# A change to a kernel

A Trainium2 kernel in Tile. Each change is traced through the code before it is run; then its result is given, and at the end why.

## The inputs

From the reference program:

~~~python
kernel_name = 'mk_seq_postln_d1_jaxref_r4_a786d5'
_drawn_inputs = setup_inputs
def setup_inputs(seed: int=0):
    np.random.seed(seed)
    _w = jnp.asarray
    def _L0_attn_setup():
        import jax, jax.numpy as jnp
        import numpy as np
        B, N, E, H = (2, 512, 256, 16)
        D = E // H
        LN_EPS = 1e-05
        key = jax.random.key(seed)
        k1, k2 = jax.random.split(key)
        x = jax.random.normal(k1, (B, N, E), dtype=jnp.float32)
        gamma = jnp.ones((E,), dtype=jnp.float32)
        beta = jnp.zeros((E,), dtype=jnp.float32)
        w_qkv = jax.random.normal(k2, (3 * E, E), dtype=jnp.float32) * E ** (-0.5)
        return {'x': x, 'gamma': gamma, 'beta': beta, 'w_qkv': w_qkv}
    _L0_attn_in = _L0_attn_setup()
    def _L0_ffn_setup():
        import jax, jax.numpy as jnp
        import numpy as np
        D_IN, D_HID = (256, 1024)
        def _ternary(key, shape):
            return jax.random.randint(key, shape, -1, 2).astype(jnp.float32)
        def _tlin(x, w, s):
            return jnp.einsum('bsi,oi->bso', x, w) * s
        key = jax.random.key(seed)
        ks = jax.random.split(key, 12)
        inv = lambda fan: 1.0 / np.sqrt(fan).astype(np.float32)
        return {'x': jax.random.normal(ks[0], (4, 512, D_IN), dtype=jnp.float32), 'w1_w': _ternary(ks[1], (D_HID, D_IN)), 'w1_s': jax.random.uniform(ks[2], (D_HID,), dtype=jnp.float32) * inv(D_IN), 'w2_w': _ternary(ks[3], (D_HID, D_IN)), 'w2_s': jax.random.uniform(ks[4], (D_HID,), dtype=jnp.float32) * inv(D_IN), 'h1_w': _ternary(ks[5], (D_HID, D_HID)), 'h1_s': jax.random.uniform(ks[6], (D_HID,), dtype=jnp.float32) * inv(D_HID), 'h2_w': _ternary(ks[7], (D_HID, D_HID)), 'h2_s': jax.random.uniform(ks[8], (D_HID,), dtype=jnp.float32) * inv(D_HID), 'w3_w': _ternary(ks[9], (D_IN, D_HID)), 'w3_s': jax.random.uniform(ks[10], (D_IN,), dtype=jnp.float32) * inv(D_HID)}
    _L0_ffn_in = _L0_ffn_setup()
    _d = {'L0_attn_x': _L0_attn_in['x'], 'L0_attn_gamma': _L0_attn_in['gamma'], 'L0_attn_beta': _L0_attn_in['beta'], 'L0_attn_w_qkv': _L0_attn_in['w_qkv'], 'L0_ffn_w1_w': _L0_ffn_in['w1_w'], 'L0_ffn_w1_s': _L0_ffn_in['w1_s'], 'L0_ffn_w2_w': _L0_ffn_in['w2_w'], 'L0_ffn_w2_s': _L0_ffn_in['w2_s'], 'L0_ffn_h1_w': _L0_ffn_in['h1_w'], 'L0_ffn_h1_s': _L0_ffn_in['h1_s'], 'L0_ffn_h2_w': _L0_ffn_in['h2_w'], 'L0_ffn_h2_s': _L0_ffn_in['h2_s'], 'L0_ffn_w3_w': _L0_ffn_in['w3_w'], 'L0_ffn_w3_s': _L0_ffn_in['w3_s']}
    _x0 = _d['L0_attn_x']
    _d['L0_attn_x'] = jax.random.normal(jax.random.fold_in(jax.random.key(seed), 1), (1, 4096, 256), dtype=_x0.dtype)
    del _x0
    return _d
def setup_inputs(seed=0):
    import zlib
    import numpy as np
    out = dict(_drawn_inputs(seed))
    spreads = {'L0_attn_gamma': (1.0, 0.2), 'L0_attn_beta': (0.0, 0.1)}
    factors = {'L0_ffn_w1_w': 8.0,
     'L0_ffn_w1_s': 8.0,
     'L0_ffn_w2_w': 8.0,
     'L0_ffn_w2_s': 8.0,
     'L0_ffn_h1_w': 8.0,
     'L0_ffn_h1_s': 8.0,
     'L0_ffn_h2_w': 8.0,
     'L0_ffn_h2_s': 8.0,
     'L0_ffn_w3_w': 8.0,
     'L0_ffn_w3_s': 8.0}
    for name, (base, spread) in spreads.items():
        noise = np.random.default_rng([zlib.crc32(name.encode()), seed]).standard_normal(out[name].shape)
        drawn = base * np.exp(spread * noise) if base else spread * noise
        out[name] = jnp.asarray(drawn.astype(out[name].dtype))
    for name, factor in factors.items():
        out[name] = (out[name] * factor).astype(out[name].dtype)
    return out
~~~

## The kernel

This version passes the check below. Parts that the changes do not touch are left out, as marked.

~~~python
from contextlib import ExitStack, contextmanager
import concourse.bass as bass
import concourse.tile as tile
from concourse import mybir
from concourse.masks import make_identity
F32 = mybir.dt.float32
FR = mybir.dt.float32r
AF = mybir.ActivationFunctionType
ALU = mybir.AluOpType
AX = mybir.AxisListType
PSUM = bass.MemoryType.PSUM
DRAM = bass.MemoryType.DRAM
N, E, H, D = 4096, 256, 16, 16
HID = 1024
HALF = 512
# ... lines 16 to 21 stand in the diff
QB = 4
EXTRA = 5.0
HOLD = 5
# ... lines 25 to 32 stand in the diff
TRANSPOSE = 0.14
BLOCK = 84.0
NEG = -3e38
WEIGHTS = (("w1T", 2, HID), ("w2T", 2, HID), ("h1T", 8, HID), ("h2T", 8, HID), ("w3T", 8, E))
def tokens(ap):
    return ap.rearrange("(t p) e -> p t e", p=P)
class Layer:
    def __init__(self, tc, a):
        self.tc, self.nc, self.a = tc, tc.nc, a
# ... lines 42 to 51 stand in the diff
        block = self.nc.cur_bb.bb
        start = len(block.instructions)
        yield
        last = {}
        for i in block.instructions[start:]:
            if i.engine in engines:
                if i.engine in last:
                    self.after(i, last[i.engine])
                last[i.engine] = i.name
    def chain(self, key):
        inst = self.nc.cur_bb.bb.instructions[-1]
# ... lines 63 to 68 stand in the diff
            dram = self.pool(ctx, "dram", space=DRAM)
            cst = self.pool(ctx, "cst")
            self.small = self.pool(ctx, "small", 4)
            self.qaug = [dram.tile([H, 48, B], F32, name=f"qaug{b}") for b in range(NB)]
            self.kaug = [dram.tile([H, KR, B], F32, name=f"kaug{b}") for b in range(NB)]
            self.vaug = [dram.tile([NQ, P, 4, 4, D + 1], F32, name=f"vaug{b}") for b in range(NB)]
            self.attn = [dram.tile([B, E], F32, name=f"attn{b}") for b in range(NB)]
            self.ident = cst.tile([P, P], F32, name="ident")
            make_identity(nc, self.ident)
            self.mhalf = cst.tile([P, 4], F32, name="mhalf")
            nc.gpsimd.memset(self.mhalf, -0.5)
            self.wbad = cst.tile([P, 22], F32, name="wbad")
            self.wseq = (
                [("glu", g, 0) for g in range(4)]
                + [(n, g, k) for n in ("h1T", "h2T") for g in range(4) for k in range(2)]
                + [("w3T", 0, k) for k in range(2)]
            )
            self.sc = {}
            for n in ("w1_s", "w2_s", "h1_s", "h2_s"):
                self.sc[n] = cst.tile([P, 8], F32, name=n)
            self.w1_half = cst.tile([P, 8], F32, name="w1_half")
            self.s3 = cst.tile([P, E], F32, name="s3")
            with ExitStack() as fctx, self.in_order(mybir.EngineType.PE):
                self.layer(fctx)
            bad = self.verdict(cst)
            with tc.If(bad > 0), ExitStack() as gctx:
                self.general(gctx)
    def scales(self):
        for n, t in self.sc.items():
            self.nc.sync.dma_start(t, self.a[n].rearrange("(c p) -> p c", p=P))
        self.nc.gpsimd.tensor_scalar(self.w1_half, self.sc["w1_s"], 0.5, None, ALU.mult)
        s3 = self.a["w3_s"].rearrange("(o f) -> o f", o=1)
        self.nc.sync.dma_start(self.s3, s3.broadcast_to([P, E]))
    def layernorm(self, dst, src):
        nc, small = self.nc, self.small
        mv = small.tile([P, 4, 2], F32, name="mv")
        for t in range(4):
            st = small.tile([P, 6], F32, name="st")
            nc.vector.bn_stats(st, src[:, t])
            nc.vector.bn_aggr(mv[:, t], st)
        ve = small.tile([P, 4], F32, name="ve")
        nc.gpsimd.tensor_scalar(ve, mv[:, :, 1], EPS, None, ALU.add)
        rs = small.tile([P, 4], F32, name="rs")
        nc.gpsimd.tensor_tensor(rs, ve, self.mhalf, ALU.pow)
        mr = small.tile([P, 4], F32, name="mr")
        nc.vector.scalar_tensor_tensor(mr, mv[:, :, 0], -1.0, rs, ALU.mult, ALU.mult)
# ... lines 115 to 121 stand in the diff
            xb = wk.tile([P, 4, E], F32, name="xb")
            nc.sync.dma_start(xb, tokens(a["x"][b * B : (b + 1) * B]))
            self.layernorm(xb, xb)
            return xb
# ... lines 126 to 132 stand in the diff
                    xn[:, c], tp, AF.Identity, bias=bet[:, c : c + 1], scale=gam[:, c : c + 1]
                )
                yield 4 * TRANSPOSE, True
            xh = wk.tile([P, 2, B], FR, name="xh")
            nc.vector.tensor_copy(xh, xn)
            xl = wk.tile([P, 2, B], FR, name="xl")
            nc.vector.tensor_tensor(xl, xn, xh.bitcast(F32), ALU.subtract)
            parts[b] = xh, xl
        w = one.tile([P, 2, 3 * E], F32, name="wqkv")
# ... lines 142 to 146 left out
        parts = {}
        with self.tc.high_priority():
            xb = norm(0)
            yield from front(0, xb)
        xb = norm(1)
        wh = one.tile([P, 2, 3 * E], FR, name="wh")
        nc.vector.tensor_copy(wh, w)
        wl = one.tile([P, 2, 3 * E], FR, name="wl")
        nc.vector.tensor_tensor(wl, w, wh.bitcast(F32), ALU.subtract)
        ones = one.tile([32, B], F32, name="ones")
        nc.gpsimd.memset(ones, 1.0)
        vst = [one.tile([P, NQ, 4, 4, D + 1], F32, name=f"vst{i}") for i in range(2)]
        for v in vst:
            nc.gpsimd.memset(v, 1.0)
        for b in range(NB):
# ... lines 162 to 173 stand in the diff
                nc.vector.tensor_tensor(kl, kp, kh.bitcast(F32), ALU.subtract)
                for g, i in enumerate(order):
                    for T in range(2):
# ... lines 177 to 183 stand in the diff
                        yield from front(b + 1, xb)
# ... lines 185 to 203 stand in the diff
        ctx = actx
        one = self.pool(ctx, "a1")
        small = self.pool(ctx, "as", 3)
        mk = self.pool(ctx, "mk", 2)
        sk = self.pool(ctx, "sk", 2)
# ... lines 209 to 215 stand in the diff
        self.tail = False
        self.ahead = 0.0
        finished = set()
        queue = list(ORDER[:-1])
        slots = [None] * SLOTS
        turn = 0
        project = self.projections(pctx)
        def piece():
            nonlocal project, turn
            if project:
                for x in project:
                    return x
                project = None
                pctx.close()
                self.feed_pools(fctx)
            for _ in range(SLOTS):
                if not slots[turn] and queue and queue[0] in finished:
                    slots[turn] = self.feed(queue.pop(0), turn)
                if slots[turn]:
# ... lines 235 to 261 stand in the diff
        tri = one.tile([P, P], FR, name="tri")
        nc.vector.tensor_copy(tri, tri_f)
        opsum = ps.tile([P, B], F32, name="opsum")
        nc.vector.memset(opsum, 0.0)
        self.scales()
        steps = [(qb, qd) for qb in ORDER for qd in range(NQ)]
        order = {
            "m": [(qb, qd, kb) for qb, qd in steps for kb in range(qb + 1)],
            "s": [(qb, qd, kb) for qb, qd in steps for kb in [qb] + list(range(qb))],
        }
        loaded, tiles = {"m": 0, "s": 0}, {}
        def fetch(kind, key):
            seq = order[kind]
            j = seq.index(key)
            while loaded[kind] < min(j + 2, len(seq)) and seq[loaded[kind]][2] <= self.projected:
                qb, qd, kb = nxt = seq[loaded[kind]]
                kt = (mk if kind == "m" else sk).tile([P, 2, B], FR, name=kind + "k")
# ... lines 279 to 285 stand in the diff
                    vt = sk.tile([P, 4, 4, D + 1], F32, name="vk")
                    nc.sync.dma_start(
                        vt.rearrange("p t h d -> p (t h d)"), self.vaug[kb][qd].rearrange("p t h d -> p (t h d)")
                    )
                tiles[kind, nxt] = kt, vt
                loaded[kind] += 1
# ... lines 292 to 302 stand in the diff
            for kb in range(qb + 1):
                kt, _ = fetch("m", (qb, qd, kb))
# ... lines 305 to 366 stand in the diff
            for j in range(4):
                nc.tensor.matmul(
                    opsum[32 * j : 32 * j + D + 1, lo:], vt[:, t, j], pt[j // 2][:, j % 2, lo:],
                    start=first, stop=last,
                )
            if not last:
                return
# ... lines 374 to 380 stand in the diff
                rl = small.tile([P, 4, 4], F32, name="rl")
                nc.vector.reciprocal(rl, trv[:, :, :, D])
                ao = wk.tile([P, 4, 4, D], F32, name="ao")
                nc.vector.tensor_tensor(ao, trv[:, :, :, 0:D], rl.unsqueeze(3).to_broadcast([P, 4, 4, D]), ALU.mult)
                nc.sync.dma_start(
                    tokens(self.attn[qb][:, qd * 64 : (qd + 1) * 64]), ao.rearrange("p t j d -> p t (j d)")
# ... lines 387 to 412 stand in the diff
                extra = min(EXTRA, 0.8 * size[i])
                lead = size[i] + extra
                yield False
# ... lines 416 to 483 stand in the diff
        for _ in self.feed(ORDER[-1], 0):
            pass
    def feed_pools(self, ctx):
        self.fw = [self.pool(ctx, f"fw{i}", 3, side="right") for i in range(SLOTS)]
        self.fa = self.pool(ctx, "fa", 4, side="right")
        self.fk = self.pool(ctx, "fk", side="right")
        self.ft = self.pool(ctx, "ft", 2, side="right")
        self.wtiles = [[], []]
    def weights(self, slot, n):
        while len(self.wtiles[slot]) < min(n, len(self.wseq)):
            wt = self.fw[slot].tile([P, 4, 256], FR, name="wt")
            for dst, src in self.sources(len(self.wtiles[slot]), wt):
                self.nc.gpsimd.dma_start(dst, src)
            self.wtiles[slot].append(wt)
        return self.wtiles[slot]
    def start(self, b, slot):
        nc, fk = self.nc, self.fk
        x1 = fk.tile([P, 4, E], F32, name=f"x1{slot}")
        nc.sync.dma_start(x1, tokens(self.a["x"][b * B : (b + 1) * B]))
        at = fk.tile([P, 4, E], F32, name="at")
        nc.sync.dma_start(at, tokens(self.attn[b]))
        nc.gpsimd.tensor_tensor(at, x1, at, ALU.add)
        self.layernorm(x1, at)
        return x1
    def sources(self, j, wt):
        n, g, k = self.wseq[j]
        cols = slice(256 * g, 256 * (g + 1))
        view = lambda name: self.a[name].rearrange("(k p) c -> p k c", p=P)
        if n == "glu":
            return [(wt[:, 2 * i : 2 * i + 2], view(("w1T", "w2T")[i])[:, :, cols]) for i in range(2)]
        return [(wt, view(n)[:, 4 * k : 4 * k + 4, cols])]
    def inspect(self, j, wt):
        nc = self.nc
        raw = self.traw.tile([P, 4, 256], F32, name="raw")
        for dst, src in self.sources(j, raw):
            nc.sync.dma_start(dst, src)
        nc.vector.scalar_tensor_tensor(
            raw, raw, 1.0, wt.bitcast(F32), ALU.mult, ALU.not_equal, accum_out=self.wbad[:, j : j + 1]
        )
# ... lines 523 to 532 stand in the diff
        def pause(n):
            until = self.clock + n
            while self.clock < until and not self.tail:
                yield None, True
        def split(src, hi, lo):
            eng = nc.vector if self.tail else nc.gpsimd
            eng.tensor_copy(hi, src)
            eng.tensor_tensor(lo, src, hi.bitcast(F32), ALU.subtract)
        def pair(pool=None):
# ... lines 542 to 611 stand in the diff
                    self.chain("table")
                self.hold = HOLD
                self.ahead += HOLD / 2
                h = [pair(), pair()]
# ... lines 616 to 639 stand in the diff
        nc.gpsimd.tensor_tensor(ys, ys, x1, ALU.add)
        self.layernorm(ys, ys)
        nc.sync.dma_start(tokens(a["out"][b * B : (b + 1) * B]), ys)
    def general(self, ctx):
        nc, a, sc = self.nc, self.a, self.sc
        fk = self.fk = self.pool(ctx, "fkg")
        fw = self.pool(ctx, "fwg")
        hp = self.pool(ctx, "hpg", 16)
        tmp = self.pool(ctx, "tmpg", 3)
        ps = self.pool(ctx, "fpsg", 8, space=PSUM)
        w = []
        for name, kc, cols in WEIGHTS:
            w.append(fw.tile([P, kc, cols], F32, name=name))
            nc.sync.dma_start(w[-1], a[name].rearrange("(k p) c -> p k c", p=P))
        w1, w2, h1, h2, w3 = w
        bank = lambda: ps.tile([P, B], F32, name="bank")
        def product(wt, c, parts):
            out = bank()
            for k, v in enumerate(parts):
                nc.tensor.matmul(out, wt[:, k, c * P : (c + 1) * P], v, start=k == 0, stop=k == len(parts) - 1)
            return out
        for b in range(NB):
            x1 = self.start(b, 0)
            xt = fk.tile([P, 2, B], F32, name="xt")
            for c in range(2):
                tp = bank()
# ... lines 666 to 670 left out
            for c in range(8):
# ... lines 672 to 674 left out
                h.append(hp.tile([P, B], F32, name="h"))
                nc.vector.scalar_tensor_tensor(h[-1], s2, sc["w2_s"][:, c : c + 1], g, ALU.mult, ALU.mult)
            for wt, sn in ((h1, "h1_s"), (h2, "h2_s")):
                parts, h = h, []
                for c in range(8):
                    s = product(wt, c, parts)
                    h.append(hp.tile([P, B], F32, name="h"))
                    nc.scalar.activation(h[-1], s, AF.Gelu, scale=sc[sn][:, c : c + 1])
            ys = fk.tile([P, 4, E], F32, name="ys")
            for u in range(2):
                yp = bank().rearrange("p (t e) -> p t e", e=E)
# ... lines 686 to 695 left out
    def verdict(self, cst):
        nc = self.nc
        with ExitStack() as ctx:
            ps = self.pool(ctx, "vps", space=PSUM)
            bad = cst.tile([P, 1], F32, name="bad")
            nc.vector.tensor_reduce(bad, self.wbad, AX.X, ALU.add)
            one = cst.tile([P, 1], F32, name="one")
# ... lines 703 to 710 left out
def kernel(**inputs):
# ... lines 712 to 727 left out
    aps = {
        k[:-3]: nc.dram_tensor(k, v.shape, mybir.dt.from_np(v.dtype), kind="ExternalInput").ap()
        for k, v in arrays.items()
    }
    aps["out"] = nc.dram_tensor("out", (N, E), F32, kind="ExternalOutput").ap()
# ... lines 733 to 736 left out
~~~

## The check

Each version is built for the chip and then run in the instruction-level simulator with its race detector on. The run must end, and the outputs must be finite and agree with the reference within bounds. A version can fail by a data race, a semaphore race, a deadlock, NaN or inf, wrong values, a read of memory that it has not written, or a refusal by the build. The simulator fills memory that was never written with NaN and refuses most reads of bytes that still belong to an earlier tile. Tile gives a tile its slot at its first write; tiles of one tag take their slots in the order in which the code first writes them, while other ready work may be reordered; a deadlock over slots is found when the kernel is built.

## Change 1, to the kernel above

~~~diff
--- before.py
+++ after.py
@@ -16,6 +16,7 @@
 EPS = 1e-5
 P = 128
 B = 512
+KH = P // 2
 NB = N // B
 NQ = H // 4
 KR = 50
@@ -25,8 +26,9 @@
 BACK = 0.06
 PB = 7
 SLOTS = 2
-ROW = 3
-EARLY = 2.0
+LAG = 3
+MOST = 4
+SLACK = 2.0
 ORDER = (0, 1, 3, 4, 5, 6, 7, 2)
 FIRST = 2
 MM = 0.233
@@ -42,10 +44,9 @@
         self.last = {}
     def pool(self, ctx, name, bufs=1, **kw):
         return ctx.enter_context(self.tc.tile_pool(name=name, bufs=bufs, reuse_waits="tile", **kw))
-    def after(self, inst, name):
+    def after(self, inst, name, kind=mybir.DependencyClass.NoSync):
         self.tc.add_manual_dep(
-            inst, name, mybir.DependencyInfo(mybir.DependencyClass.NoSync, mybir.DependencyReason.DATA),
-            reason="in order",
+            inst, name, mybir.DependencyInfo(kind, mybir.DependencyReason.DATA), reason="in order"
         )
     @contextmanager
     def in_order(self, *engines):
@@ -63,6 +64,42 @@
         if key in self.last:
             self.after(inst, self.last[key])
         self.last[key] = inst.name
+    def duo(self):
+        return self.ps.tile([P, 2, B], F32, name="f", tag="f", bufs=4 if self.plain else 1)
+    def single(self):
+        if self.plain:
+            return self.duo()[:, 0]
+        return self.ps.tile([P, B], F32, name="s", tag="s", bufs=5)
+    def free(self):
+        while self.clock < self.taken and not self.plain:
+            yield None, True
+    def products2(self, outs, ops, cost):
+        n = len(ops[0])
+        if self.plain:
+            for out, op in zip(outs, ops):
+                for j, (w, x) in enumerate(op):
+                    self.nc.tensor.matmul(out, w, x, start=j == 0, stop=j == n - 1)
+                    if j % 8 == 7 or j == n - 1:
+                        yield cost * (j % 8 + 1), j == n - 1
+            return
+        for turn in range(2):
+            self.midway = turn == 1
+            while turn and self.apart < 2:
+                yield None, True
+            for j in range(n):
+                for e in range(2):
+                    rows = slice(P // 2 * e, P // 2 * (e + 1))
+                    w, x = ops[e ^ turn][j]
+                    self.nc.tensor.matmul(
+                        outs[e ^ turn], w[rows], x[rows], start=turn == j == 0, stop=turn == 1 and j == n - 1
+                    )
+                    inst = self.nc.cur_bb.bb.instructions[-1]
+                    if turn and not j and not e:
+                        self.after(inst, last, mybir.DependencyClass.Sync)
+                    last = inst.name
+                self.apart = 0
+                self.midway = turn == 0 or j < n - 1
+                yield cost, j == n - 1
     def run(self):
         tc, nc, a = self.tc, self.nc, self.a
         with ExitStack() as ctx:
@@ -115,7 +152,7 @@
         for t in range(4):
             nc.scalar.activation(dst[:, t], src[:, t], AF.Identity, bias=mr[:, t : t + 1], scale=rs[:, t : t + 1])
     def projections(self, ctx):
-        nc, a, ps = self.nc, self.a, self.ps
+        nc, a = self.nc, self.a
         one = self.pool(ctx, "p1", side="right")
         wk = self.pool(ctx, "pw", 2, side="right")
         def norm(b):
@@ -126,7 +163,7 @@
         def front(b, xb):
             xn = wk.tile([P, 2, B], F32, name="xn", bufs=1)
             for c in range(2):
-                tp = ps.tile([P, B], F32, name="m", tag="m")
+                tp = self.single()
                 for t in range(4):
                     nc.tensor.transpose(tp[:, t * P : (t + 1) * P], xb[:, t, c * P : (c + 1) * P], self.ident)
                 nc.scalar.activation(
@@ -162,12 +199,14 @@
             xh, xl = parts.pop(b)
             prods = [(wh, xh, c) for c in range(2)] + [(wl, xh, c) for c in range(2)] + [(wh, xl, c) for c in range(2)]
             for off, dst, order in ((E, self.kaug, (0, 0, 1)), (0, self.qaug, (0, 1, 0))):
-                kp = ps.tile([P, 2, B], F32, name="s", tag="s", bufs=3)
-                for T in range(2):
-                    for n, (wp, xp, c) in enumerate(prods):
-                        nc.tensor.matmul(
-                            kp[:, T], wp[:, c, off + T * P : off + (T + 1) * P], xp[:, c], start=n == 0, stop=n == 5
-                        )
+                yield from self.free()
+                kp = self.duo()
+                yield from self.products2(
+                    [kp[:, T] for T in range(2)],
+                    [[(wp[:, c, off + T * P : off + (T + 1) * P], xp[:, c]) for wp, xp, c in prods] for T in range(2)],
+                    MM,
+                )
+                self.taken = self.clock + 4
                 kh = wk.tile([P, 2, B], FR, name="kh")
                 nc.scalar.copy(kh, kp)
                 kl = wk.tile([P, 2, B], FR, name="kl")
@@ -177,7 +216,6 @@
                         (nc.scalar if b == 0 and i == 0 else nc.sync).dma_start(
                             dst[b][8 * T : 8 * T + 8, 16 * g : 16 * g + 16, :], (kh, kl)[i][:, T].bitcast(F32)
                         )
-                yield 12 * MM, True
                 if dst is self.kaug:
                     nc.sync.dma_start(self.kaug[b][:, 48:KR, :], ones)
                     if b + 1 < NB:
@@ -185,19 +223,23 @@
                         if b + 2 < NB:
                             xb = norm(b + 2)
             v = vst[b % 2]
-            vps = ps.tile([P, 4, E], F32, name="s", tag="s", bufs=3)
-            for t in range(4):
-                for n, (wp, xp, c) in enumerate(prods):
-                    nc.tensor.matmul(
-                        vps[:, t], xp[:, c, t * P : (t + 1) * P], wp[:, c, 2 * E :], start=n == 0, stop=n == 5
-                    )
+            yield from self.free()
+            vps = self.duo().rearrange("p u (t e) -> p (u t) e", e=E)
+            for t in range(2):
+                yield from self.products2(
+                    [vps[:, u] for u in (t, t + 2)],
+                    [[(xp[:, c, u * P : (u + 1) * P], wp[:, c, 2 * E :]) for wp, xp, c in prods] for u in (t, t + 2)],
+                    MM / 2,
+                )
+            self.taken = self.clock + 3
             for t in range(4):
                 nc.scalar.copy(v[:, :, t, :, 0:D], vps[:, t].rearrange("p (q h d) -> p q h d", q=NQ, d=D))
             nc.sync.dma_start(
                 self.vaug[b].rearrange("q p t h d -> p q (t h d)"), v.rearrange("p q t h d -> p q (t h d)")
             )
             self.projected = b
-            yield 12 * MM, True
+            if self.plain:
+                yield 0.0, True
     def layer(self, ctx):
         nc = self.nc
         actx, pctx, fctx = ExitStack(), ExitStack(), ctx
@@ -209,7 +251,12 @@
         qp = self.pool(ctx, "qp", QB)
         pp = self.pool(ctx, "pp", PB)
         wk = self.pool(ctx, "aw", 2)
-        ps = self.ps = self.pool(ctx, "aps", space=PSUM)
+        sctx = ExitStack()
+        self.ps = self.pool(sctx, "sps", space=PSUM)
+        self.plain = True
+        self.apart = 0
+        self.midway = False
+        self.taken = 0
         self.projected = -1
         self.clock = 0
         self.hold = 0
@@ -235,27 +282,29 @@
                     x = next(slots[turn], None)
                     if x is None:
                         slots[turn] = None
-                    elif x[0] is not None:
+                    elif x[0] is not None or self.midway:
                         return x
                 turn = (turn + 1) % SLOTS
             return None, True
         while self.projected < FIRST - 1:
             piece()
-        half = P // 2
+        sctx.close()
+        ps = self.ps = self.pool(ctx, "aps", space=PSUM)
+        self.plain = False
         pick_f = wk.tile([P, 2, P], F32, name="ao")
         nc.gpsimd.memset(pick_f, 0.0)
         tri_f = wk.tile([P, P], F32, name="ao")
         nc.gpsimd.memset(tri_f, NEG)
         for e in range(2):
-            rows = slice(half * e, half * (e + 1))
+            rows = slice(KH * e, KH * (e + 1))
             for i in range(2):
                 nc.vector.tensor_copy(
-                    pick_f[rows, i, half * i : half * (i + 1)], self.ident[rows, half * e : half * (e + 1)]
+                    pick_f[rows, i, KH * i : KH * (i + 1)], self.ident[rows, KH * e : KH * (e + 1)]
                 )
-            nc.gpsimd.memset(tri_f[rows, 0:half], 0.0)
+            nc.gpsimd.memset(tri_f[rows, 0:KH], 0.0)
             nc.gpsimd.affine_select(
-                out=tri_f[rows, 0:half], in_=tri_f[rows, 0:half], compare_op=ALU.is_ge, fill=NEG, base=0,
-                pattern=[[-1, half]], channel_multiplier=1,
+                out=tri_f[rows, 0:KH], in_=tri_f[rows, 0:KH], compare_op=ALU.is_ge, fill=NEG, base=0,
+                pattern=[[-1, KH]], channel_multiplier=1,
             )
         pick = one.tile([P, 2, P], FR, name="pick")
         nc.vector.tensor_copy(pick, pick_f)
@@ -279,7 +328,7 @@
                 for e in range(2):
                     hs = slice(4 * qd + e, 4 * qd + 4, 2)
                     nc.sync.dma_start(
-                        kt[half * e : half * e + KR].bitcast(F32), self.kaug[kb][hs].rearrange("r p t -> p r t")
+                        kt[KH * e : KH * e + KR].bitcast(F32), self.kaug[kb][hs].rearrange("r p t -> p r t")
                     )
                 vt = None
                 if kind == "s":
@@ -292,11 +341,12 @@
             return tiles[kind, key]
         qtile = {}
         def row_max(qb, qd):
+            nonlocal wa
             qt = qtile[qb, qd] = qp.tile([P, 2, B], FR, name="qt")
             for e in range(2):
                 hs = slice(4 * qd + e, 4 * qd + 4, 2)
                 nc.sync.dma_start(
-                    qt[half * e : half * e + 48].bitcast(F32), self.qaug[qb][hs].rearrange("r p t -> p r t")
+                    qt[KH * e : KH * e + 48].bitcast(F32), self.qaug[qb][hs].rearrange("r p t -> p r t")
                 )
             mp = small.tile([P, 2, 2, 4, NB], F32, name="mp")
             nc.gpsimd.memset(mp, NEG)
@@ -305,62 +355,62 @@
                 for t in range(4):
                     k1 = (t + 1) * P if kb == qb else B
                     for r in range(2):
-                        m = ps.tile([P, 2, B], F32, name="s", tag="s", bufs=3)
-                        for e in range(2):
-                            rows = slice(half * e, half * e + 48)
-                            nc.tensor.matmul(
-                                m[:, e, :k1], qt[rows, r, t * P : (t + 1) * P], kt[rows, r, :k1],
-                                start=True, stop=kb != qb,
-                            )
-                        for i in range(2 if kb == qb else 0):
-                            for e in range(2):
-                                rows = slice(half * e, half * (e + 1))
-                                nc.tensor.matmul(
-                                    m[:, e, k1 - P + half * i : k1], pick[rows, i], tri[rows, : P - half * i],
-                                    start=False, stop=i == 1,
-                                )
-                        nc.vector.tensor_reduce(mp[:, r, :, t, kb], m[:, :, :k1], AX.X, ALU.max)
-                        yield k1 / (2 * B)
+                        def half(e, kb=kb, kt=kt, t=t, k1=k1, r=r):
+                            m = self.single()
+                            rows = slice(KH * e, KH * e + 48)
+                            whole = slice(KH * e, KH * (e + 1))
+                            todo = [(m[:, :k1], qt[rows, r, t * P : (t + 1) * P], kt[rows, r, :k1])]
+                            if kb == qb:
+                                todo += [(m[:, k1 - P + KH * i : k1], pick[whole, i], tri[whole, : P - KH * i]) for i in range(2)]
+                            return todo, lambda: nc.vector.tensor_reduce(mp[:, r, e, t, kb : kb + 1], m[:, :k1], AX.X, ALU.max)
+                        yield half
+                        wa += k1 / (2 * B)
             mx = small.tile([P, 2, 2, 4], F32, name="mx")
             nc.vector.tensor_reduce(mx.rearrange("p e r t -> p r e t"), mp, AX.X, ALU.max)
             def rows():
-                tr = ps.tile([P, 2, B], F32, name="s", tag="s", bufs=3)[:, 0]
+                tr = self.single()
                 nc.tensor.transpose(tr[:16, :P], mx.rearrange("p e r t -> p (e r t)"), self.ident)
-                nm = small.tile([16, P], F32, name="nm")
+                nm = small.tile([16, P], F32, name="nm", bufs=2)
                 nc.scalar.mul(nm, tr[:16, :P], -1.0)
-                hl = small.tile([16, 2, P], FR, name="hl")
+                hl = small.tile([16, 2, P], FR, name="hl", bufs=2)
                 nc.scalar.mul(hl[:, 0], tr[:16, :P], -1.0)
                 nc.vector.tensor_tensor(hl[:, 1], nm, hl[:, 0].bitcast(F32), ALU.subtract)
                 for e in range(2):
                     for g in range(2):
-                        r0 = half * e + 48 + g
+                        r0 = KH * e + 48 + g
                         nc.sync.dma_start(
                             qt[r0 : r0 + 1].bitcast(F32).rearrange("o r (t q) -> o (r t) q", q=P),
                             hl[8 * e : 8 * e + 8, g].bitcast(F32),
                         )
-            late.append([2, rows])
-        def scores(qb, qd, kb, t):
+            late.append([self.clock + 5, rows])
+        def scores(qb, qd, kb, t, *ends_of):
             qt = qtile[qb, qd]
             kt, _ = fetch("s", (qb, qd, kb))
             lo = t * P if kb == qb else 0
-            pt = []
+            pt, done = [], []
             for r in range(2):
-                s = ps.tile([P, 2, B], F32, name="s", tag="s", bufs=3)
-                for e in range(2):
-                    rows = slice(half * e, half * e + KR)
-                    nc.tensor.matmul(
-                        s[:, e, lo:], kt[rows, r, t * P : (t + 1) * P], qt[rows, r, lo:], start=True, stop=True
-                    )
                 p = pp.tile([P, 2, B], F32, name="p")
-                nc.scalar.activation(p[:, :, lo:], s[:, :, lo:], AF.Exp, scale=0.25)
-                self.chain("table")
-                if kb == qb:
-                    nc.gpsimd.affine_select(
-                        out=p[:, :, lo : lo + P], in_=p[:, :, lo : lo + P], compare_op=ALU.is_ge,
-                        fill=0.0, base=0, pattern=[[0, 2], [1, P]], channel_multiplier=-1,
-                    )
                 pt.append(p)
-                yield pt
+                def half(e, r=r, p=p):
+                    s = self.single()
+                    rows = slice(KH * e, KH * e + KR)
+                    def finish():
+                        nonlocal left
+                        nc.scalar.activation(p[:, e, lo:], s[:, lo:], AF.Exp, scale=0.25)
+                        self.chain("table")
+                        done.append(e)
+                        if len(done) % 2:
+                            return
+                        if kb == qb:
+                            nc.gpsimd.affine_select(
+                                out=p[:, :, lo : lo + P], in_=p[:, :, lo : lo + P], compare_op=ALU.is_ge,
+                                fill=0.0, base=0, pattern=[[0, 2], [1, P]], channel_multiplier=-1,
+                            )
+                        if len(done) == 4:
+                            left -= 1
+                            pending.append((self.clock, qb, qd, kb, t, *ends_of, pt))
+                    return [(s[:, lo:], kt[rows, r, t * P : (t + 1) * P], qt[rows, r, lo:])], finish
+                yield half
         def product(qb, qd, kb, t, first, last, pt):
             lo = t * P if kb == qb else 0
             _, vt = tiles["s", (qb, qd, kb)]
@@ -374,7 +424,7 @@
             osb = wk.tile([P, B], F32, name="osb", bufs=1)
             nc.scalar.copy(osb, opsum)
             def divide():
-                tr = ps.tile([P, 2, B], F32, name="s", tag="s", bufs=3)[:, 0]
+                tr = self.single()
                 for t in range(4):
                     nc.tensor.transpose(tr[:, t * P : (t + 1) * P], osb[:, t * P : (t + 1) * P], self.ident)
                 trv = tr.rearrange("p (t j c) -> p t j c", j=4, c=32)
@@ -387,26 +437,27 @@
                 )
                 if qd == NQ - 1:
                     finished.add(qb)
-            late.append([2, divide])
+            late.append([self.clock + 6, divide])
         late = []
         begun, now, wa, wb = 0, 0, 0.0, 0.0
         size = [4 * qb + 2.5 for qb, _ in steps]
         left = sum(4 * (qb + 1) for qb, _ in steps)
+        ends = 4 * (steps[-1][0] + 1) * NQ
         whole = left - sum(4 * (qb + 1) for qb, _ in steps[: NQ * FIRST])
         self.done = 0.0
         lead = 0.0
         pending = []
         def ahead():
-            nonlocal begun, wa
+            nonlocal begun
             for s in steps:
                 while self.projected < s[0]:
-                    piece()
-                for w in row_max(*s):
-                    wa += w
-                    yield
+                    if piece()[0] is None:
+                        self.clock += 1
+                        apart()
+                yield from row_max(*s)
                 begun += 1
         def behind():
-            nonlocal now, wb, lead, left
+            nonlocal now, wb, lead
             for i, (qb, qd) in enumerate(steps):
                 now = i
                 grow = size[i + 1] - size[i] if i + 1 < len(steps) else 0
@@ -416,68 +467,99 @@
                 units = [(kb, t) for kb in [qb] + list(range(qb)) for t in range(4)]
                 for n, u in enumerate(units):
                     lead = size[i] + grow * n / len(units) + extra
-                    for pt in scores(qb, qd, *u):
+                    for half in scores(qb, qd, *u, n == 0, n + 1 == len(units)):
+                        yield half
                         wb += (4 - u[1]) / 8 if u[0] == qb else 0.5
                         self.ahead = max(0.0, self.ahead - BACK)
-                        if len(pt) == 2:
-                            left -= 1
-                            pending.append((self.clock, qb, qd, *u, n == 0, n + 1 == len(units), pt))
-                        yield True
         def products(n):
             for _ in range(n):
                 _, *x = pending.pop(0)
                 product(*x)
                 if x[5]:
                     break
-        def other():
+        def apart():
+            for e, m in enumerate([self.single(), self.single()]):
+                whole = slice(KH * e, KH * (e + 1))
+                nc.tensor.matmul(m[:, :P], pick[whole, 0], tri[whole], start=True, stop=True)
+            self.apart += 1
+        def slot(*halves):
+            jobs = [h(e) for e, h in enumerate(halves)]
+            for n in range(max(len(todo) for todo, _ in jobs)):
+                for todo, _ in jobs:
+                    if n < len(todo):
+                        nc.tensor.matmul(*todo[n], start=n == 0, stop=n == len(todo) - 1)
+            for _, finish in jobs:
+                finish()
             self.clock += 1
-            ready = sum(x[0] + 1 < self.clock for x in pending)
-            if ready >= 2:
+            self.apart += 1
+        def between(n=MOST):
+            if sum(x[0] + LAG <= self.clock for x in pending) >= 2:
                 products(2)
-            else:
-                owed = (NB - 1) * BLOCK * (1 - left / whole) - self.done
-                if (not project and owed < -EARLY or piece()[0] is None) and ready:
-                    products(1)
-            for x in late:
-                x[0] -= 1
+                self.apart += 2
+                return hang(0)
+            if not project:
+                part = 1 - max(0, left - ends) / (whole - ends)
+                owed = max(0.0, part) * (NB - 1 - (left > ends)) * BLOCK + SLACK - self.done
+                n = min(n, int(owed / MM))
+            while n > 0:
+                x, stop = piece()
+                if x is None or stop:
+                    break
+                n -= 1
+            return hang(8)
+        def hang(over):
             n = 0
-            while late and late[0][0] <= 0:
-                late.pop(0)[1]()
-                n += 1
+            for x in list(late):
+                if self.clock >= x[0] + (over if x[1].__name__ == "divide" else 0):
+                    late.remove(x)
+                    x[1]()
+                    n += 1
             return n
         maxima, exps = ahead(), behind()
         next(exps)
-        row, starting, more = 0, True, True
+        starting, more = True, True
         while more:
             can_m = begun < min(now + QB - 1, len(steps))
             can_s = self.hold == 0 or not can_m
             if starting:
                 can_s = can_s and begun > now and not any(f.__name__ == "rows" for _, f in late)
-            if can_m and (wa < wb + lead + self.ahead or not can_s):
-                next(maxima, None)
+            short = wb + lead + self.ahead - wa
+            mj = sj = None
+            if can_m and (short > -2 or not can_s):
+                mj = next(maxima, None)
                 self.hold = max(0, self.hold - 1)
-            elif can_s:
+            if can_s and (short < 2 or mj is None):
                 if 2 * len(pending) + 2 > PB:
                     products(1)
-                got = next(exps, None)
-                more = got is not None
-                starting = got is False
-                if got is not True:
-                    continue
+                    self.apart += 1
+                sj = next(exps, None)
+                more = sj is not None
+                starting = sj is False
+            if mj and sj:
+                slot(mj, sj)
+                between()
+                slot(sj, mj)
+            elif mj or sj:
+                slot(mj or sj, mj or sj)
+            elif starting and more:
+                self.clock += 1
             else:
-                row = ROW
-            row += 1
-            if row >= (ROW if can_m else ROW - 1):
-                row = other()
+                continue
+            between()
         while pending:
             products(1)
+            self.apart += 1
+            while not piece()[1]:
+                pass
+        self.clock += 99
         while late:
             late.pop(0)[1]()
         while queue or any(slots):
             self.clock += 1
-            piece()
+            if piece()[0] is None and self.midway:
+                apart()
         actx.close()
-        self.tail = True
+        self.tail = self.plain = True
         self.tacts = self.pool(fctx, "ta", 4)
         self.traw = self.pool(fctx, "tr", 2)
         self.tps = self.pool(fctx, "tps", 8, space=PSUM)
@@ -523,10 +605,15 @@
     def feed(self, b, slot):
         nc, a, sc, fk, ft = self.nc, self.a, self.sc, self.fk, self.ft
         self.wtiles[slot] = []
-        def bank():
+        def two():
             if self.tail:
-                return self.tps.tile([P, B], F32, name="bank")
-            return self.ps.tile([P, B], F32, name="m", tag="m")
+                return [self.tps.tile([P, B], F32, name="bank") for _ in range(2)]
+            f = self.duo()
+            return [f[:, i] for i in range(2)]
+        def run(*x):
+            for c, stop in self.products2(*x):
+                self.done += c or 0.0
+                yield c, stop
         def spent(c, stop=False):
             self.done += c
             return c, stop
@@ -542,70 +629,76 @@
             return [(pool or self.fa).tile([P, 4, B], FR, name=f"act{slot}") for _ in range(2)]
         x1 = self.start(b, slot)
         self.weights(slot, 2)
-        yield from pause(4)
+        yield from pause(16)
         xh = fk.tile([P, 2, B], FR, name="xh")
         xl = fk.tile([P, 2, B], FR, name="xl")
         for c in range(2):
-            tp = bank()
+            tp = self.tps.tile([P, B], F32, name="bank") if self.tail else self.single()
             for t in range(4):
                 nc.tensor.transpose(tp[:, t * P : (t + 1) * P], x1[:, t, c * P : (c + 1) * P], self.ident)
             nc.scalar.copy(xh[:, c], tp)
             nc.vector.tensor_tensor(xl[:, c], tp, xh[:, c].bitcast(F32), ALU.subtract)
             yield spent(4 * TRANSPOSE, True)
-        yield from pause(1)
+        yield from pause(4)
         h = []
         for c in range(8):
             if c % 4 == 0:
                 h.append(pair())
             wt = self.weights(slot, c // 2 + 2)[c // 2]
             cols = slice(P * (c % 2), P * (c % 2) + P)
-            for i in range(2):
-                s = bank()
-                for k in range(2):
-                    for n, x in enumerate((xh, xl)):
-                        nc.tensor.matmul(s, wt[:, 2 * i + k, cols], x[:, k], start=k == n == 0, stop=k == n == 1)
-                if i == 0:
-                    u = ft.tile([P, B], F32, name="u", bufs=1)
-                    nc.scalar.activation(u, s, AF.Identity, scale=self.w1_half[:, c : c + 1])
-                    th = ft.tile([P, B], F32, name="th")
-                    nc.scalar.activation(th, u, AF.Tanh)
-                    nc.vector.scalar_tensor_tensor(th, th, 1.0, u, ALU.add, ALU.mult)
-                else:
-                    nc.vector.scalar_tensor_tensor(th, s, sc["w2_s"][:, c : c + 1], th, ALU.mult, ALU.mult)
-                    split(th, *(x[:, c % 4] for x in h[-1]))
-                yield spent(4 * MM, True)
+            yield from self.free()
+            s, v = two()
+            yield from run(
+                (s, v), [[(wt[:, 2 * i + k, cols], x[:, k]) for k in range(2) for x in (xh, xl)] for i in range(2)], MM
+            )
+            self.taken = self.clock + 3
+            u = ft.tile([P, B], F32, name="u", bufs=1)
+            nc.scalar.activation(u, s, AF.Identity, scale=self.w1_half[:, c : c + 1])
+            w = ft.tile([P, B], F32, name="v", bufs=1)
+            nc.vector.tensor_scalar(w, v, sc["w2_s"][:, c : c + 1], None, ALU.mult)
+            th = ft.tile([P, B], F32, name="th")
+            nc.scalar.activation(th, u, AF.Tanh)
+            nc.vector.scalar_tensor_tensor(th, th, 1.0, u, ALU.add, ALU.mult)
+            (nc.vector if self.tail else nc.gpsimd).tensor_tensor(th, th, w, ALU.mult)
+            split(th, *(x[:, c % 4] for x in h[-1]))
             if self.tail and c % 2:
                 self.inspect(c // 2, wt)
-        yield from pause(2)
+        yield from pause(6)
         for j, sn in ((4, "h1_s"), (12, "h2_s")):
             parts, h = h, []
             if not self.tail:
                 raw = [self.fa.tile([P, 2, B], F32, name=f"raw{i}", bufs=1) for i in range(4)]
-            for c in range(8):
-                g = j + 2 * (c // 2)
+            for d in range(4):
+                g = j + 2 * d
                 wts = self.weights(slot, g + 3)[g : g + 2]
-                cols = slice(P * (c % 2), P * (c % 2) + P)
-                s = bank()
-                for k in range(8):
-                    hi, lo = parts[k // 4]
-                    for n, x in enumerate((hi, lo)):
-                        nc.tensor.matmul(
-                            s, wts[k // 4][:, k % 4, cols], x[:, k % 4], start=k == n == 0, stop=k == 7 and n == 1
-                        )
-                    if k == 3:
-                        yield spent(8 * MM)
+                yield from self.free()
+                outs = two()
+                ops = [
+                    [
+                        (wts[k // 4][:, k % 4, P * i : P * (i + 1)], x[:, k % 4])
+                        for k in range(8)
+                        for x in parts[k // 4]
+                    ]
+                    for i in range(2)
+                ]
+                yield from run(outs, ops, MM)
+                self.taken = self.clock + 3
                 if self.tail:
-                    if c % 2:
-                        for k in range(2):
-                            self.inspect(g + k, wts[k])
-                    if c % 4 == 0:
+                    for k in range(2):
+                        self.inspect(g + k, wts[k])
+                    if d % 2 == 0:
                         h.append(pair(self.tacts if j == 4 else None))
-                    th = ft.tile([P, B], F32, name="th")
-                    nc.scalar.activation(th, s, AF.Gelu, scale=sc[sn][:, c : c + 1])
-                    split(th, *(x[:, c % 4] for x in h[-1]))
-                else:
-                    nc.scalar.activation(raw[c // 2][:, c % 2], s, AF.Identity, scale=sc[sn][:, c : c + 1])
-                yield spent(8 * MM, True)
+                for i, s in enumerate(outs):
+                    c = 2 * d + i
+                    scale = sc[sn][:, c : c + 1]
+                    if self.tail:
+                        th = ft.tile([P, B], F32, name="th")
+                        nc.scalar.activation(th, s, AF.Gelu, scale=scale)
+                        split(th, *(x[:, c % 4] for x in h[-1]))
+                    elif i == 0:
+                        nc.scalar.activation(raw[d][:, i], s, AF.Identity, scale=scale)
+                    else:
+                        nc.vector.tensor_scalar(raw[d][:, i], s, scale, None, ALU.mult)
             if not self.tail:
                 for r in raw:
                     nc.scalar.activation(r, r, AF.Gelu)
@@ -616,24 +709,29 @@
                 for c in range(8):
                     split(raw[c // 2][:, c % 2], *(x[:, c % 4] for x in h[c // 4]))
                 self.weights(slot, g + 5)
-            yield from pause(9)
+            yield from pause(32)
         ys = fk.tile([P, 4, E], F32, name="at")
         wts = self.weights(slot, 22)[20:]
-        for u in range(2):
-            yp = bank().rearrange("p (t e) -> p t e", e=E)
-            for t in range(2):
-                q = (2 * u + t) * P
-                for k in range(8):
-                    hi, lo = h[k // 4]
-                    for n, x in enumerate((hi, lo)):
-                        nc.tensor.matmul(
-                            yp[:, t], x[:, k % 4, q : q + P], wts[k // 4][:, k % 4],
-                            start=k == n == 0, stop=k == 7 and n == 1,
-                        )
+        yield from self.free()
+        yps = [y.rearrange("p (t e) -> p t e", e=E) for y in two()]
+        for t in range(2):
+            yield from run(
+                [yp[:, t] for yp in yps],
+                [
+                    [
+                        (x[:, k % 4, (2 * u + t) * P : (2 * u + t + 1) * P], wts[k // 4][:, k % 4])
+                        for k in range(8)
+                        for x in h[k // 4]
+                    ]
+                    for u in range(2)
+                ],
+                MM / 2,
+            )
+        self.taken = self.clock + 4
+        for u, yp in enumerate(yps):
             nc.vector.tensor_tensor(
                 ys[:, 2 * u : 2 * u + 2], yp, self.s3.unsqueeze(1).to_broadcast([P, 2, E]), ALU.mult
             )
-            yield spent(4 * MM, True)
         if self.tail:
             for k in range(2):
                 self.inspect(20 + k, wts[k])
~~~

### Trace

1. Hunks in order.
- Constants: `KH = 64`, `LAG`, `MOST`, `SLACK`; `ROW` and `EARLY` go.
- `after` gains a `kind` argument.
- New `duo` (tag "f", 2 banks, bufs 4 or 1), `single` (tag "s", 1 bank, bufs 5), `free`, `products2` (matmuls split into row halves).
- `projections`: `tp` from `single`; `kp` and `vps` from `duo` through `products2`.
- `layer`: PSUM pool "sps" for the first blocks, then "aps"; `half` renamed `KH`.
- `row_max`, `scores`: one bank per half, emitted by `slot`; `nm`, `hl` get bufs=2; `late` holds clock times.
- `apart`, `slot`, `between`, `hang` and the main loop replace `other`.
- `feed`: `two()` and `run()`; new SBUF tile "v"; longer pauses; the yields after evacuation go.

2. PSUM space. "sps": 4 × 2 banks = 8, closed by `sctx.close()` before "aps" opens. "aps": f 2 + s 5 + `opsum` 1 = 8. Tag "m" is gone from both users. `tps` takes 8 after `actx.close()`, and with `self.tail` set `two()` uses it instead of `self.ps`. It fits exactly. SBUF gains "v" at 2 KiB per partition and loses one `nm` (512 B) and one `hl` (1 KiB); the total cannot be formed.

3. Does a tile of "sps" outlive the close? The last plain step of block 1 is `self.projected = b` then `yield 0.0, True`, after the `vps` copies. `front(2)` ran earlier in block 1 and its `tp` was read before its yield. Block 2 calls `self.duo()` afresh on the new `self.ps`. Closed by the added yield.

4. Plain `products2` in `projections`: n = 6, start at j = 0, stop at j = 5. For `vps`, u = 0,1 lie in bank 0 and u = 2,3 in bank 1. Trip t = 0 finishes u = 0 and 2; trip t = 1 starts u = 1 and 3 and clears the bits, not the data, of finished groups. Values hold.

5. Non-plain arithmetic. Turn 0: e = 0 writes `outs[0]` with rows 0:64, e = 1 writes `outs[1]` with rows 64:128; `start` is true at j = 0 for both. Turn 1: e = 0 writes `outs[1]` with rows 0:64, e = 1 writes `outs[0]` with rows 64:128, never starting; `stop` at j = n−1. Each output gets both halves of K, and `w[rows]`, `x[rows]` start at the same partition. The outputs always lie in different banks: `kp[:, T]`, `vps` u and u+2, `f[:, i]`, `yps[u]`.

6. Row tiles on one bank. The Trainium skill, "PSUM — Partial Sum Buffer", states that different row tiles may not access one bank at once and that software must synchronise them. At the turn each bank changes row tile. The line `self.after(inst, last, mybir.DependencyClass.Sync)` makes turn 1, e = 0 (bank 1, tile 0) wait on the last matmul of turn 0 (bank 1, tile 64). That covers bank 1 directly. Turn 1, e = 1 writes bank 0 from tile 64 against turn 0's tile-0 writes there. The Trainium skill, "TensorE: Matmul & The Clock Gate", states that matmuls start and end in program order, so the awaited matmul finishing implies the earlier bank-0 ones finished, and e = 1 starts after the waiting e = 0. `in_order` keeps PE in written order; its edge uses the NoSync default on neighbours, and the neighbour here is not `last`, since `apart >= 2` puts other matmuls between.

7. The second call on the same `duo` (t = 1 of `vps` and of `yps`). Call t = 0 ends with e = 0 on bank 1 (tile 0), then e = 1 on bank 0 (tile 64). Call t = 1 opens with e = 0 on bank 0 from tile 0 with `start=True`, then e = 1 on bank 1 from tile 64. Both banks change row tile again. Is it ordered? The guard is `if turn and not j and not e`, false at turn 0. The wait `while turn and self.apart < 2` is also skipped at turn 0. The columns are disjoint (u = 0 is columns 0:256 of bank 0, u = 1 is 256:512), and no reader lies between: the copies follow the `for t` loop.

8. What lies between them in program order? The last step yields `cost, True`, and `between` breaks on `stop`, so a `slot` usually intervenes. Those matmuls write "s" banks and do not wait on the "f" writes by any printed line; a semaphore wait of a fresh "s" slot is on ScalarE or VectorE readers of earlier "s" tiles. Such a reader may follow a matmul later than the end of call t = 0 only when enough slots pass: with 5 slots and two tiles per `slot`, the tiles taken in the next `slot` wait on readers of tiles written before that last step. One `slot` between two `between` calls is the ordinary case in the main loop, so no completion wait separates the calls.

9. Tighter case. In `ahead`, `while self.projected < s[0]: if piece()[0] is None` calls `piece` back to back, with `apart()` only on a None. In the closing `while queue or any(slots)` loop likewise, `apart()` runs only when `self.midway`; after the stop step of turn 1 `midway` is false, so call t = 1 of the final `yps` product follows call t = 0 directly: bank 0 from tile 64, then bank 0 from tile 0, adjacent on PE, with queue order alone. Whether feeds remain in that loop: block 7 finishes before block 2's attention, and `owed` budgets `NB - 1 - (left > ends)` blocks, so it is likely but not certain. The boundary itself occurs for `vps` of blocks 2 to 7 and seven feeds on every schedule.

10. "s" slot reuse across row tiles: each new tile waits on the release of the old one, which follows its reader, which follows its matmul. `apart` tiles have no reader: a bank written from tile 0 may later be written from tile 64 with a PE-to-PE release between; a second, weaker suspect unless that release waits for completion. Within `slot`, each job keeps one row tile on its own bank, including the mask matmuls with `whole`.

11. Slots on "f" with bufs 1. Could two feeds hold it at once? Evacuation is emitted on the resume after the last yield, together with `self.taken`. `piece` returns without advancing `turn` when a cost is yielded or `self.midway` holds, so the same generator resumes; it yields None next in `free` or `pause`, after its readers are written. Between the t calls the yield carries a cost, so `turn` stays. Feeds begin only once `project` is exhausted. No cycle.

12. Closures. `row_max.half` binds its loop values by default; `scores.half` reads `lo`, `kt`, `t` of its own call. `slot(mj, sj)`, `slot(sj, mj)` run e = 0 and 1 of each before the next `next`. `wa` is added after resume; `mx` is reduced after the last halves. `done` reaches 4 on r = 1, and the pending tuple keeps the layout of `product`. `mp[:, r, e, t, kb:kb+1]` is 2-D, from PSUM on VectorE.

13. Feed values: `th = (tanh(u)+1)·u·w`, with `w = v·w2_s`, as before. GpSimd reads SBUF only. `g` after the d loop is j + 6, as before. The local `slot` function and `feed`'s argument are in separate scopes.

14. Weighing. Space, arithmetic and slots close. The explicit Sync covers the turn inside one `products2` call only. The open fault is the change of row tile on both "f" banks between the two t calls, first met at `vps` of block 2, with no completion wait on the page. The forecast is a PSUM bank conflict; a pass would need waits from interposed `slot` work to order every such boundary.

Verdict before the run: it fails with a data race (chance of passing: 42 in 100).

### Result

The version failed with a data race.

~~~text
PsumBankConflict: PSUM bank conflict (core 0): PE WRITE(f_533) and the earlier PE WRITE(f_533) both use PSUM bank 7, partitions 0-31, and nothing orders them: the earlier instruction is PE instruction #156 and engine PE is only synchronized with PE instructions through #151. PSUM collision: two Tensor Engine matmuls from different row tiles (stationary operands at SBUF partitions 64 and 0, tiling mode 64x128) write the same PSUM bank quadrant (partitions 0-127 and 0-127) without ordering. The PE array runs different row tiles of one tiling mode concurrently; on trn2 this is NRT error 1004 (PSUM_COLLISION) at 4 or more fp32 columns per matmul and silently wrong sums at 1-2 columns.
Prior Instruction I-555 :  PE Matmult out=[dt.float32@f_533_set+512:[[1024, 128], [1, 512]]] in=[dt.float32r@xl_380_set+66048:[[1024, 64], [1, 512]], dt.float32r@wh_212_set+99456:[[1536, 64], [1, 128]]] start_tensor_calc=False stop_tensor_calc=False tile_size=(64, 128) tile_position=(64, 0) 
Current Instruction I-576 :  PE Matmult out=[dt.float32@f_533_set+512:[[1024, 128], [1, 512]]] in=[dt.float32r@xh_378_set:[[1024, 64], [1, 512]], dt.float32r@wh_212_set+384:[[1536, 64], [1, 128]]] start_tensor_calc=False stop_tensor_calc=False tile_size=(64, 128) tile_position=(0, 0) 
~~~

## Trying a fix

The conflict lies inside one `products2` call, where step 6 took the turn as covered. I-555 is turn 0's last matmul: wh offset 99456 = 64·1536 + 768 + 384, so rows 64, `c` = 1, `kaug`, writing `outs[1]`. I-576 opens turn 1 on that bank from rows 0. The `Sync` edge names exactly this pair, yet PE is synchronized only through #151, not #156: the PE-to-PE edge gave no completion wait. A repair needs a wait through another engine: VectorE reads the bank last written after each turn, and the next turn's write waits for that read. Doing so after both turns also closes the boundary of steps 7 to 9. The reader-less tiles of `apart`, step 10's suspect, get one too.

~~~diff
--- before.py
+++ after.py
@@ -71,4 +71,7 @@
             return self.duo()[:, 0]
         return self.ps.tile([P, B], F32, name="s", tag="s", bufs=5)
+    def fence(self, bank):
+        seen = self.small.tile([P, 1], F32, name="st")
+        self.nc.vector.tensor_copy(seen, bank[:, 0:1])
     def free(self):
         while self.clock < self.taken and not self.plain:
@@ -94,8 +97,6 @@
                         outs[e ^ turn], w[rows], x[rows], start=turn == j == 0, stop=turn == 1 and j == n - 1
                     )
-                    inst = self.nc.cur_bb.bb.instructions[-1]
-                    if turn and not j and not e:
-                        self.after(inst, last, mybir.DependencyClass.Sync)
-                    last = inst.name
+                if j == n - 1:
+                    self.fence(outs[1 - turn])
                 self.apart = 0
                 self.midway = turn == 0 or j < n - 1
@@ -482,4 +483,5 @@
                 whole = slice(KH * e, KH * (e + 1))
                 nc.tensor.matmul(m[:, :P], pick[whole, 0], tri[whole], start=True, stop=True)
+                self.fence(m)
             self.apart += 1
         def slot(*halves):
~~~

Each turn's last matmul writes `outs[1 - turn]`; VectorE waits for it, and the next turn opens on that same bank, so PE waits for VectorE and is synchronized past the whole turn. Across the `t` calls the columns differ, so that case rests on Tile's ordering by bank. The copies share the tag "st", adding no SBUF. Risks are the simulator's view of a partial sum read in mid-group and a second fault hidden so far; the cure should outweigh them. Chance of passing: 73 in 100.

The patched version stopped with an error in the simulator.

~~~text
RuntimeError: Attempt to read from psum tensor f_533 but that data is in the middle of an accumulation group. 
~~~

### A second try, on top of the first

The first try's patch fell short, its cause stands unrefuted: `fence(outs[1 - turn])` reads an f bank after turn 0, whose matmuls have `stop` false, so `f_533` is still in an open group, and the simulator refuses such a read. The stop came before the row-tile conflict could be judged again. The wait through VectorE can instead run over another, closed bank. A matmul with `start` and `stop` true into a tile of `single`, a VectorE copy from it, and a second matmul into the same tile supply that: the second waits for the copy, the copy for the first, and the first follows the old turn in PE order. It is needed before turn 1, and before turn 0 unless the `duo` is fresh, which waits for its readers.

~~~diff
--- before.py
+++ after.py
@@ -65,5 +65,11 @@
             self.after(inst, self.last[key])
         self.last[key] = inst.name
+    def cross(self, w, x):
+        m = self.single()
+        for _ in range(2):
+            self.nc.tensor.matmul(m[:, :P], w[: P // 2], x[: P // 2, :P], start=True, stop=True)
+            self.fence(m)
     def duo(self):
+        self.fresh = True
         return self.ps.tile([P, 2, B], F32, name="f", tag="f", bufs=4 if self.plain else 1)
     def single(self):
@@ -90,4 +96,7 @@
             while turn and self.apart < 2:
                 yield None, True
+            if not self.fresh:
+                self.cross(*ops[0][0])
+            self.fresh = False
             for j in range(n):
                 for e in range(2):
@@ -97,6 +106,4 @@
                         outs[e ^ turn], w[rows], x[rows], start=turn == j == 0, stop=turn == 1 and j == n - 1
                     )
-                if j == n - 1:
-                    self.fence(outs[1 - turn])
                 self.apart = 0
                 self.midway = turn == 0 or j < n - 1
~~~

The copy now reads a closed group, and the second matmul of `cross` cannot start before it, so PE is synchronized past every matmul of the old turn before either f bank changes row tile, at the turn and between the `t` calls. Both matmuls of `cross` use one row tile, and their tile has a last reader. It takes one more "s" tile per crossing, no new space. A fault further on, never yet reached, is the main risk. Chance of passing: 76 in 100.

The patched version passed the check.

The run bears out the wait through VectorE: `cross` puts the second matmul behind a copy that follows the old turn, so the fault is cured, though the patched version was not run on a chip. No run tested the crossing between the `t` calls, or the readers in `apart`, alone. At each crossing PE now waits for a VectorE copy; the two-slot delay before turn 1 stays as it was.

## Why change 1 failed

Tile gives two accesses of PE to one PSUM bank of one tile queue order only, and writes from different row tiles of one tiling mode to one bank quadrant need more: a wait for completion or an explicit drain. A wait through another engine, which the first try called needed, is one way to get it. Before the change `kp`, `vps` and the products of `feed` were made with whole 128-row matmuls.

The first try met a second rule: the simulator refuses a read inside an open accumulation group, though the Trainium skill, "PSUM — Partial Sum Buffer", allows a synchronised one in hardware.

On a chip an overlap means error 1004; whether the interposed matmuls prevent overlap is not run.

The trace in hindsight. The forecast was right, but by a wrong cause: step 7 blamed the boundary between the two `t` calls, whereas the message names the turn inside the `kp` call.

- Step 6, "That covers bank 1 directly", is false: that pair is unordered. It guessed that a PE-to-PE `Sync` edge yields a wait; its bank-0 argument falls with it.
- Step 14, "The explicit Sync covers the turn", is false likewise, so naming the `t` boundary as the open fault missed the turn on `kp`, which comes before `vps` of block 2.

The failing run stopped before the `t` boundary of steps 7 to 9. The patched version calls `cross` there too, and gives the `apart` tiles of step 10 readers.

To carry over. When split matmuls of one tiling mode make a PSUM bank quadrant change row tile, check that every such change waits on a real completion signal or stands behind an explicit drain. A manual `Sync` edge between two PE matmuls gave none here, while a wait on another engine's reader of a later matmul did.
